# A change to a kernel

A Trainium2 kernel in Tile. Each change is traced through the code before it is run; then its result is given, and at the end why.

## The inputs

The reference program's inputs, by name, type and shape:

~~~text
x: float32 [4, 512, 256]
ctx_2048: float32 [4, 1024, 512]
mask_S_fk1: float32 [512]
mask_S_fk0: float32 [512]
L0_xattn_Wq: float32 [256, 1024]
L0_xattn_Wk: float32 [512, 1024]
L0_xattn_Wv: float32 [512, 1024]
L0_xattn_Wo: float32 [1024, 256]
L0_xattn_bo: float32 [256]
L0_xattn_token_indices_A: int32 [2]
L0_xattn_token_indices_B: int32 [2]
L1_xattn_wq: float32 [256, 256]
L1_xattn_wk: float32 [512, 64]
L1_xattn_wv: float32 [512, 64]
L1_xattn_wo: float32 [256, 256]
L1_xattn_norm_w: float32 [256]
L2_xattn_Wq: float32 [256, 1024]
L2_xattn_Wk: float32 [512, 1024]
L2_xattn_Wv: float32 [512, 1024]
L2_xattn_Wo: float32 [1024, 256]
L2_xattn_bo: float32 [256]
L2_xattn_token_indices_A: int32 [2]
L2_xattn_token_indices_B: int32 [2]
L3_xattn_Wq: float32 [256, 1024]
L3_xattn_Wk: float32 [512, 1024]
L3_xattn_Wv: float32 [512, 1024]
L3_xattn_Wo: float32 [1024, 256]
L3_xattn_bo: float32 [256]
L3_xattn_token_indices_A: int32 [2]
L3_xattn_token_indices_B: int32 [2]
~~~

## The kernel

This version passes the check below.

~~~python
from contextlib import ExitStack
import concourse.bass as bass
import concourse.tile as tile
from concourse import mybir
from concourse.masks import make_identity
from concourse._compat import with_exitstack
FP = mybir.dt.float32
BF = mybir.dt.bfloat16
I32 = mybir.dt.int32
AF = mybir.ActivationFunctionType
ALU = mybir.AluOpType
AX = mybir.AxisListType
PSUM = bass.MemoryType.PSUM
P = 128
B, S, C = 4, 512, 256
T, CT = 1024, 512
NI = S // P
NT = T // P
KC = C // P
KT = CT // P
EPS = 1e-5
SUPPRESS = 20.0
class Group:
    def __init__(self, **kw):
        self.__dict__.update(kw)
        self.masked = self.l != 1
        self.rows = [slice(64 * j, 64 * (j + 1)) for j in range(2)]
        self.name = f"{self.l}_{self.b}_{self.u}"
def units(b):
    out = []
    for l in range(4):
        for u in range(8):
            out.append(
                Group(l=l, b=b, u=u, p=u, r=u // 2, h=u % 2, first=u == 0, last=u == 7)
            )
    return out
TURNS = (
    "0000000011000010101010110000000011000001010101010100101011111100"
    "1101010101010101011011111001010101001100010100111111110011111111"
)
def order():
    streams = [units(0) + units(2), units(1) + units(3)]
    return [streams[int(s)].pop(0) for s in TURNS]
@with_exitstack
def kernel_body(ctx: ExitStack, tc: tile.TileContext, a: dict, out: bass.AP):
    nc = tc.nc
    def pool(name, **kw):
        return ctx.enter_context(tc.tile_pool(name=name, bufs=1, **kw))
    sb = pool("sb")
    ps = pool("ps", space=PSUM)
    def t_(shape, tag, name, bufs=1, dtype=FP):
        return sb.tile(shape, dtype, tag=tag, name=name, bufs=bufs)
    ps_all = ps.tile([P, 4, 1024], FP, tag="ps", name="ps")
    places = [0, 1, 2, 3]
    class Place:
        def __init__(self):
            self.n = places.pop(0)
            self.ap = ps_all[:, self.n, :]
        def back(self):
            places.append(self.n)
    st_all = t_([P, 2, NT + 1, 2 * S], "st", "st")
    def st_slot(n):
        return st_all[:, n // (NT + 1), n % (NT + 1), :]
    ctx.enter_context(tc.manual_schedule())
    ident = t_([P, P], "ident", "ident")
    make_identity(nc, ident)
    ones = t_([P, P], "ones", "ones")
    nc.vector.memset(ones, 1.0)
    eps = t_([P, 1], "eps", "eps")
    nc.vector.memset(eps, EPS)
    sel = t_([P, 4, 32], "sel", "sel")
    nc.vector.tensor_copy(
        sel, ident.rearrange("p (g d) -> p g d", d=32)[:, :, 16:17].to_broadcast([P, 4, 32])
    )
    def one_row(j):
        t = ident[:, j : j + 1]
        return t
    part = t_([P, 5], "part", "part")
    for n in range(3):
        nc.vector.tensor_tensor(part[:, n : n + 1], one_row(n), one_row(3 + n), ALU.add)
        nc.vector.tensor_tensor(part[:, n : n + 1], part[:, n : n + 1], one_row(64 + n), ALU.add)
        nc.vector.tensor_tensor(part[:, n : n + 1], part[:, n : n + 1], one_row(67 + n), ALU.add)
    for n in range(2):
        nc.vector.reduce_sum(part[:, 3 + n : 4 + n], ident[:, 3 * n : 3 * n + 3], axis=AX.X)
        rest = t_([P, 1], "rest", f"rest{n}")
        nc.vector.reduce_sum(rest, ident[:, 64 + 3 * n : 64 + 3 * n + 3], axis=AX.X)
        nc.vector.tensor_tensor(part[:, 3 + n : 4 + n], part[:, 3 + n : 4 + n], rest, ALU.add)
    aug_q = t_([P, S], "aug_q", "aug_q", dtype=BF)
    aug_k = {}
    MASKED = (0, 2, 3)
    NX = 4 * len(MASKED)
    FAR = 4.0 * T
    rank = t_([P, NX], "rank", "rank")
    key_rows = {}
    def order_keys():
        tok_i = t_([P, NX], "tok_i", "tok_i", dtype=I32)
        for i, l in enumerate(MASKED):
            for j, n in enumerate("AB"):
                at = 4 * i + 2 * j
                (nc.sync, nc.scalar, nc.gpsimd)[i].dma_start(
                    out=tok_i[:, at : at + 2],
                    in_=a[f"L{l}_xattn_token_indices_{n}"].partition_broadcast(P),
                )
        def room(n, k=NX):
            return st_slot(17)[:, n * 256 : n * 256 + k]
        def square(n):
            return room(n, NX * NX).rearrange("p (j i) -> p j i", i=NX)
        def of_j(t):
            return t.rearrange("p (j o) -> p j o", o=1).to_broadcast([P, NX, NX])
        def of_i(t):
            return t.rearrange("p (o i) -> p o i", o=1).to_broadcast([P, NX, NX])
        tok, valid, first, far = (t_([P, NX], n, n) for n in ("tok", "valid", "first", "far"))
        pos, key = t_([P, NT], "pos", "pos"), t_([P, NT], "key", "key")
        col, some = t_([P, 1], "col", "col"), t_([P, 4], "some", "some")
        before = square(0)
        nc.gpsimd.iota(
            before, pattern=[[1, NX], [-1, NX]], base=0, channel_multiplier=0,
            allow_small_or_imprecise_dtypes=True,
        )
        nc.gpsimd.iota(
            pos, pattern=[[P, NT]], base=0, channel_multiplier=1, allow_small_or_imprecise_dtypes=True
        )
        nc.vector.tensor_copy(tok, tok_i)
        nc.vector.tensor_scalar(far, tok, 0.0, float(T), ALU.is_lt, ALU.mult)
        nc.vector.tensor_tensor(tok, tok, far, ALU.add)
        nc.vector.tensor_scalar(valid, tok, 0.0, None, ALU.is_ge)
        nc.vector.scalar_tensor_tensor(valid, tok, float(T), valid, ALU.is_lt, ALU.mult)
        same = square(1)
        nc.vector.tensor_tensor(same, of_j(tok), of_i(tok), ALU.is_equal)
        nc.vector.scalar_tensor_tensor(same, before, 0.5, same, ALU.is_gt, ALU.mult)
        nc.vector.tensor_reduce(first, same, AX.X, ALU.max)
        nc.vector.scalar_tensor_tensor(first, first, 0.5, valid, ALU.is_lt, ALU.mult)
        nc.vector.tensor_tensor(same, of_j(tok), of_i(tok), ALU.is_gt)
        nc.vector.tensor_tensor(same, same, of_i(first), ALU.mult)
        nc.vector.reduce_sum(rank, same, axis=AX.X)
        nc.vector.reduce_sum(some[:, 0:1], first, axis=AX.X)
        nc.vector.tensor_tensor(far, tok, rank, ALU.subtract)
        nc.vector.scalar_tensor_tensor(far, far, -FAR, first, ALU.add, ALU.mult)
        nc.vector.tensor_scalar(far, far, FAR, None, ALU.add)
        nc.vector.tensor_copy(col, pos[:, 0:1])
        nc.vector.tensor_scalar(pos, pos, some[:, 0:1], None, ALU.subtract)
        beyond = room(2, NT * NX).rearrange("p (t j) -> p t j", j=NX)
        nc.vector.tensor_tensor(
            beyond, pos.rearrange("p (t o) -> p t o", o=1).to_broadcast([P, NT, NX]),
            far.rearrange("p (o j) -> p o j", o=1).to_broadcast([P, NT, NX]), ALU.is_ge,
        )
        nc.vector.reduce_sum(key, beyond, axis=AX.X)
        nc.vector.tensor_tensor(key, key, pos, ALU.add)
        nc.vector.tensor_scalar(far, rank, col, None, ALU.is_equal)
        nc.vector.tensor_tensor(far, far, first, ALU.mult)
        nc.vector.tensor_tensor(far, far, tok, ALU.mult)
        nc.vector.reduce_sum(some[:, 1:2], far, axis=AX.X)
        nc.vector.tensor_scalar(some[:, 2:3], pos[:, 0:1], 0.0, None, ALU.is_ge)
        nc.vector.scalar_tensor_tensor(
            key[:, 0:1], key[:, 0:1], some[:, 2:3], some[:, 1:2], ALU.mult, ALU.add
        )
        for b in range(B):
            key_rows[b] = t_([P, NT], f"key_rows{b}", f"key_rows{b}", dtype=I32)
            nc.vector.tensor_scalar(key_rows[b], key, float(T * b), None, ALU.add)
        nc.vector.scalar_tensor_tensor(rank, rank, 1.0, valid, ALU.add, ALU.mult)
        nc.vector.tensor_scalar(rank, rank, 1.0, None, ALU.subtract)
    def load_masks():
        def st_tile(name, shape, _n=[8]):
            _n[0] += 1
            return st_slot(_n[0])[:, 0 : shape[1]]
        m = st_tile("mask", (P, S))
        nc.vector.memset(m, 0.0)
        for j in range(2):
            for n, name in enumerate(("mask_S_fk1", "mask_S_fk0")):
                nc.sync.dma_start(
                    out=m[64 * j + 3 * n : 64 * j + 3 * n + 3, :], in_=a[name].partition_broadcast(3)
                )
        nc.vector.tensor_scalar(m, m, 1.0, SUPPRESS, ALU.subtract, ALU.mult)
        total = st_tile("mask_total", (P, S))
        nc.vector.memset(total, 0.0)
        for n in range(3):
            low = st_tile(f"mask_bf{n}", (P, S)).bitcast(BF)[:, 0:S]
            nc.vector.tensor_copy(low, m)
            wide = st_tile(f"mask_wide{n}", (P, S))
            nc.vector.tensor_copy(wide, low)
            nc.vector.scalar_tensor_tensor(
                total, wide, part[:, n : n + 1], total, ALU.mult, ALU.add
            )
            if n < 2:
                nc.vector.tensor_tensor(m, m, wide, ALU.subtract)
        nc.vector.tensor_copy(aug_q, total)
    def make_keys():
        key = st_slot(15)[:, 0:P]
        nc.gpsimd.iota(
            key, pattern=[[1, P]], base=0, channel_multiplier=0, allow_small_or_imprecise_dtypes=True
        )
        for i, l in enumerate(MASKED):
            at = []
            for j in range(2):
                t = st_slot(15 + i // 2)[:, (1 + 2 * (i % 2) + j) * P : (2 + 2 * (i % 2) + j) * P]
                one, two = (rank[:, 4 * i + 2 * j + n : 4 * i + 2 * j + n + 1] for n in range(2))
                nc.vector.tensor_scalar(t, key, one, None, ALU.is_equal)
                nc.vector.scalar_tensor_tensor(t, key, two, t, ALU.is_equal, ALU.max)
                at.append(t)
            nc.vector.scalar_tensor_tensor(at[0], at[1], 0.5, at[0], ALU.is_lt, ALU.mult)
            nc.vector.tensor_scalar(at[0], at[0], part[:, 3:4], None, ALU.mult)
            aug_k[l] = t_([P, P], f"aug_k{l}", f"aug_k{l}", dtype=BF)
            nc.vector.scalar_tensor_tensor(
                aug_k[l], at[1], part[:, 4:5], at[0], ALU.mult, ALU.add
            )
    columns = {}
    def load_column(name):
        t = t_([P, KC], "col" + name, "col" + name)
        nc.sync.dma_start(out=t, in_=a[name].rearrange("(k p) -> p k", p=P))
        columns[name] = t
    xs, ctx_t = {}, {}
    def new_state(l, b):
        xs[l, b] = t_([P, KC, S], "x", f"x_{l}_{b}", bufs=5)
        return xs[l, b]
    def load_parts(b, first):
        at_slot = [-1]
        def raw_tile(name, shape):
            if not first:
                return t_(list(shape), "stage", name)
            at_slot[0] += 1
            return st_slot(at_slot[0]).rearrange("p (i c) -> p i c", i=shape[1])
        def part_x():
            raw = raw_tile(f"xraw{b}", (P, NI, C))
            nc.sync.dma_start(out=raw, in_=a["x"][b].rearrange("(i p) c -> p i c", p=P))
            def rest():
                x = new_state(0, b)
                w = Place()
                m = w.ap
                for kc in range(KC):
                    for i in range(NI):
                        nc.tensor.transpose(
                            m[:, kc * S + i * P : kc * S + (i + 1) * P],
                            raw[:, i, kc * P : (kc + 1) * P], ident,
                        )
                return lambda: (nc.scalar.copy(x, m.rearrange("p (k q) -> p k q", q=S)), w.back())
            return rest
        def part_ctx(n):
            if n == 0:
                ctx_t[b] = t_([P, KT, T], "ctx", f"ctx{b}", bufs=3)
            raw = raw_tile(f"craw_{b}_{n}", (P, 2, CT))
            for i in range(2):
                nc.gpsimd.indirect_dma_start(
                    out=raw[:, i, :], out_offset=None,
                    in_=a["ctx_2048"].rearrange("b t c -> (b t) c"),
                    in_offset=bass.IndirectOffsetOnAxis(
                        ap=key_rows[b][:, 2 * n + i : 2 * n + i + 1], axis=0
                    ),
                )
            def rest():
                w = Place()
                m = w.ap
                for k in range(KT):
                    for i in range(2):
                        nc.tensor.transpose(
                            m[:, (2 * k + i) * P : (2 * k + i + 1) * P],
                            raw[:, i, k * P : (k + 1) * P], ident,
                        )
                def evacuate():
                    nc.scalar.copy(
                        ctx_t[b][:, :, 2 * n * P : 2 * (n + 1) * P],
                        m.rearrange("p (k q) -> p k q", q=2 * P),
                    )
                    w.back()
                return evacuate
            return rest
        context = [lambda n=n: part_ctx(n) for n in range(4)]
        return [part_x] + context if first else context + [part_x]
    def w_tile(g, n, kk, bufs):
        return t_([P, kk, P], f"w{n}", f"w{n}_{g.name}", bufs=bufs)
    def load_k(g):
        if g.masked or g.first:
            g.wk = load_kv(g, "k")
    def load_kv(g, n):
        w = w_tile(g, n, KT, 2)
        if g.masked:
            nc.sync.dma_start(
                out=w,
                in_=a[f"L{g.l}_xattn_W{n}"][:, g.p * P : (g.p + 1) * P].rearrange("(k p) c -> p k c", p=P),
            )
        else:
            nc.gpsimd.memset(w, 0.0)
            for k in range(KT):
                nc.sync.dma_start(
                    out=w[:, k, :].rearrange("p (g d) -> p g d", d=32)[:, :, 0:16],
                    in_=a[f"L1_xattn_w{n}"][k * P : (k + 1) * P, :].rearrange("p (g d) -> p g d", d=16),
                )
        return w
    def load_qvo(g):
        if g.masked or g.first:
            g.wv = load_kv(g, "v")
        if g.masked:
            cols = slice(g.p * P, (g.p + 1) * P)
            g.wq = w_tile(g, "q", KC, 2)
            nc.sync.dma_start(
                out=g.wq, in_=a[f"L{g.l}_xattn_Wq"][:, cols].rearrange("(k p) c -> p k c", p=P)
            )
            g.wo = t_([P, C], "wo", f"wo_{g.name}", bufs=5)
            nc.sync.dma_start(out=g.wo, in_=a[f"L{g.l}_xattn_Wo"][cols, :])
        elif g.h == 0:
            g.wq = w_tile(g, "q", KC, 2)
            nc.gpsimd.memset(g.wq, 0.0)
            for k in range(KC):
                nc.sync.dma_start(
                    out=g.wq[:, k, :].rearrange("p (g d) -> p g d", d=32)[:, :, 0:16],
                    in_=a["L1_xattn_wq"][k * P : (k + 1) * P, :].rearrange(
                        "p (g r d) -> p g r d", r=4, d=16
                    )[:, :, g.r, :],
                )
        else:
            g.wo = t_([P, C], "wo", f"wo_{g.name}", bufs=5)
            nc.gpsimd.memset(g.wo, 0.0)
            for i in range(4):
                at = 64 * i + 16 * g.r
                nc.sync.dma_start(out=g.wo[32 * i : 32 * i + 16, :], in_=a["L1_xattn_wo"][at : at + 16, :])
    gq = {}
    def k_half(g, n):
        if not g.masked:
            return k_grouped(g, n)
        if n == 0:
            g.kt = t_([P, T], "kt", f"kt_{g.name}", bufs=2)
        w = Place()
        m = w.ap[:, 0:512]
        for k in range(KT):
            nc.tensor.matmul(
                m, lhsT=g.wk[:, k, :], rhs=ctx_t[g.b][:, k, n * 512 : (n + 1) * 512],
                start=(k == 0), stop=(k == KT - 1),
            )
        return lambda: (nc.scalar.copy(g.kt[:, n * 512 : (n + 1) * 512], m), w.back())
    def k_grouped(g, h):
        if h == 0:
            g.kts = [t_([P, T // 2], f"kt1{i}", f"kt1{i}_{g.name}") for i in range(2)]
            g.kt = g.kts[0]
        w = Place()
        m = w.ap[:, 0:512]
        for k in range(KT):
            for odd in range(2):
                nc.tensor.matmul(
                    m[64 * odd : 64 * (odd + 1), :], lhsT=g.wk[:, k, 64 * h : 64 * (h + 1)],
                    rhs=ctx_t[g.b][:, k, :].rearrange("p (i e q) -> p e i q", e=2, q=P)[:, odd],
                    start=(k == 0), stop=(k == KT - 1),
                )
        return lambda: (nc.scalar.copy(g.kts[h], m), w.back())
    def v_half(g, n):
        if n == 0:
            g.v = t_([P, NT, P], "v" if g.masked else "v1", f"v_{g.name}", bufs=2 if g.masked else 1)
        w = Place()
        m = w.ap[:, 0:512]
        for t in range(4):
            for k in range(KT):
                nc.tensor.matmul(
                    m[:, t * P : (t + 1) * P],
                    lhsT=ctx_t[g.b][:, k, (4 * n + t) * P : (4 * n + t + 1) * P], rhs=g.wv[:, k, :],
                    start=(k == 0), stop=(k == KT - 1),
                )
        def evacuate():
            nc.scalar.copy(g.v[:, 4 * n : 4 * n + 4, :], m.rearrange("p (t q) -> p t q", q=P))
            w.back()
            if not g.masked:
                v = g.v.rearrange("p t (g d) -> p t g d", d=32)
                nc.vector.memset(v[:, 4 * n : 4 * n + 4, :, 16:17], 1.0)
        return evacuate
    def project_q(g):
        if g.masked:
            g.qt = t_([P, S], "qt", f"qt_{g.name}", bufs=2)
        else:
            g.qts = [t_([P, S], f"qt1{i}", f"qt1{i}_{g.name}") for i in range(2)]
            g.qt = g.qts[0]
        x = xs[g.l, g.b] if g.masked else gq[g.b, "xn"]
        w = Place()
        m = w.ap[:, 0:S]
        for k in range(KC):
            nc.tensor.matmul(m, lhsT=g.wq[:, k, :], rhs=x[:, k, :], start=(k == 0), stop=(k == KC - 1))
        def evacuate():
            if g.masked:
                nc.scalar.mul(g.qt, m, 0.125)
            else:
                for h in range(2):
                    here, there = (slice(64 * i, 64 * (i + 1)) for i in (h, 1 - h))
                    nc.scalar.mul(g.qts[h][here, :], m[here, :], 0.25)
                    nc.sync.dma_start(out=g.qts[h][there, :], in_=g.qts[h][here, :])
            w.back()
        return evacuate
    def reciprocal_rows(out_, in_, room):
        turned = room[:, 0:S]
        short = t_([P, S // 32, 1], "short", f"short{len(turns)}")
        turns.append(0)
        nc.vector.transpose(turned, in_)
        nc.vector.reciprocal(short, turned.rearrange("p (c r) -> p c r", r=32)[:, :, 0:1])
        nc.vector.transpose(
            out_.rearrange("p (c r) -> p c r", r=32), short.to_broadcast([P, S // 32, 32])
        )
    turns = []
    def norm_square(b):
        gq[b, "xn"] = t_([P, KC, S], "xn", f"xn{b}")
        nc.scalar.activation(gq[b, "xn"], xs[1, b], AF.Square)
    def rms_norm(b, room):
        x, xn, nw = xs[1, b], gq[b, "xn"], columns["L1_xattn_norm_w"]
        w = Place()
        m = w.ap[:, 0:S]
        for k in range(KC):
            nc.tensor.matmul(m, lhsT=ones, rhs=xn[:, k, :], start=(k == 0), stop=(k == KC - 1))
        def evacuate():
            inv = t_([P, S], "stage", f"inv{b}")
            nc.scalar.activation(inv, m, AF.Sqrt, bias=eps, scale=1.0 / C)
            w.back()
            reciprocal_rows(inv, inv, room)
            for k in range(KC):
                nc.vector.scalar_tensor_tensor(
                    xn[:, k, :], x[:, k, :], nw[:, k : k + 1], inv, ALU.mult, ALU.mult
                )
        return evacuate
    def scores_grouped(g, between):
        for i in range(NT // 2):
            ws = [Place(), Place()]
            for odd in range(2):
                for j in range(2):
                    rows = slice(64 * odd + 32 * j, 64 * odd + 32 * (j + 1))
                    nc.tensor.matmul(
                        ws[odd].ap[:, j * S : (j + 1) * S], lhsT=g.kt[rows, i * P : (i + 1) * P],
                        rhs=g.qt[rows, :], start=True, stop=True,
                    )
            for odd in range(2):
                keep_logits(g, 2 * i + odd, ws[odd])
            if between:
                between.pop(0)()
    def keep_logits(g, t, w):
        nc.scalar.copy(g.st[t], w.ap)
        w.back()
        if t:
            nc.vector.tensor_tensor(g.mx, g.st[0] if t == 1 else g.mx, g.st[t], ALU.max)
    def scores(g, between):
        g.st = [st_slot((NT + 1) * g.ring + t) for t in range(NT)]
        g.mx = st_slot((NT + 1) * g.ring + NT)
        if not g.masked:
            return scores_grouped(g, between)
        for t in range(NT):
            w = Place()
            m = w.ap
            keys = slice(t * P, (t + 1) * P)
            for j in range(2):
                nc.tensor.matmul(
                    m[:, j * S : (j + 1) * S], lhsT=g.kt[g.rows[j], keys], rhs=g.qt[g.rows[j], :],
                    start=True, stop=t > 0,
                )
            if t == 0:
                for j in range(2):
                    nc.tensor.matmul(
                        m[:, j * S : (j + 1) * S], lhsT=aug_k[g.l][g.rows[j], keys],
                        rhs=aug_q[g.rows[j], :], start=False, stop=True,
                    )
            keep_logits(g, t, w)
    def attend(g, blocks=range(NT)):
        if blocks[0] == 0:
            g.place = Place()
            g.po, g.psum = g.place.ap[:, 0:S], g.place.ap[:, S : 2 * S]
        for t in blocks:
            for j in range(2):
                rows = g.rows[j]
                if not g.masked:
                    rows = slice(64 * g.h + 32 * j, 64 * g.h + 32 * (j + 1))
                at, first, last = rows, 0, NT - 1
                if not g.masked:
                    at = slice(64 * (t % 2) + 32 * j, 64 * (t % 2) + 32 * (j + 1))
                    first, last = t % 2, NT - 2 + t % 2
                nc.tensor.matmul(
                    g.po[at, :], lhsT=g.v[:, t, rows], rhs=g.st[t][:, j * S : (j + 1) * S],
                    start=(t == first), stop=(t == last),
                )
    def keep_out(g):
        if g.h == 0:
            gq[g.b, "o"] = t_([P, S], "o1", f"o1_{g.name}")
        half = gq[g.b, "o"][64 * g.h : 64 * (g.h + 1), :]
        nc.scalar.copy(half, g.po[0:64, :])
        nc.vector.tensor_tensor(half, half, g.po[64:128, :], ALU.add)
        if g.h == 0:
            g.place.back()
    def sums(g):
        if g.masked:
            for j in range(2):
                nc.tensor.matmul(
                    g.psum[g.rows[j], :], lhsT=ones[:, 0:64], rhs=g.acc[:, j * S : (j + 1) * S],
                    start=True, stop=True,
                )
        else:
            nc.tensor.matmul(
                g.psum, lhsT=sel.rearrange("p g d -> p (g d)"), rhs=gq[g.b, "o"], start=True, stop=True
            )
    def max_rows(g):
        g.mcol = t_([P, 2 * NI], "mcol", f"mcol_{g.name}", bufs=2)
        w = Place()
        m = w.ap
        for n in range(2 * NI):
            nc.tensor.transpose(m[:, n * P : (n + 1) * P], g.mx[:, n * P : (n + 1) * P], ident)
        nc.vector.tensor_reduce(g.mcol, m.rearrange("p (n k) -> p n k", k=P), AX.X, ALU.max)
        w.back()
    def max_rows_turned(g):
        g.mcol = t_([P, 2 * NI], "mcol", f"mcol_{g.name}", bufs=2)
        quarter = t_([P, 32], "quarter", f"quarter_{g.name}")
        half = t_([64, 32], "half", f"half_{g.name}")
        nc.vector.tensor_reduce(
            quarter, g.mx.rearrange("p (b x) -> p b x", x=32), AX.X, ALU.max, apply_transpose=True
        )
        nc.vector.tensor_tensor(half, quarter[0:64, :], quarter[64:128, :], ALU.max)
        of = half.rearrange("x (c h) -> x h c", h=4)
        for h in range(4):
            nc.vector.tensor_tensor(
                g.mcol[32 * h : 32 * (h + 1), :], of[0:32, h, :], of[32:64, h, :], ALU.max
            )
    def max_everywhere(g):
        g.mb_place = Place()
        g.mb = g.mb_place.ap
        for n in range(2 * NI):
            nc.tensor.transpose(
                g.mb[:, n * P : (n + 1) * P], g.mcol[:, n : n + 1].to_broadcast([P, P]), ident
            )
    def exponentials(g, t):
        st = g.st[t]
        nc.vector.tensor_tensor(st, st, g.mb, ALU.subtract)
        if t == NT - 1:
            g.mb_place.back()
        nc.scalar.activation(st, st, AF.Exp)
        if not g.masked or t == 0:
            return
        g.acc = g.mx
        if t < g.now:
            running_sum(g, t)
    def attend_last(g):
        g.place = Place()
        g.po, g.psum = g.place.ap[:, 0:S], g.place.ap[:, S : 2 * S]
        parts_of = [g.st[t] for t in range(g.now, NT)] + [g.acc]
        def add(n):
            for j in range(2):
                nc.tensor.matmul(
                    g.psum[g.rows[j], :], lhsT=ones[:, 0:64], rhs=parts_of[n][:, j * S : (j + 1) * S],
                    start=(n == 0), stop=(n == NT - g.now),
                )
        for t in range(NT):
            for j in range(2):
                nc.tensor.matmul(
                    g.po[g.rows[j], :], lhsT=g.v[:, t, g.rows[j]], rhs=g.st[t][:, j * S : (j + 1) * S],
                    start=(t == 0), stop=(t == NT - 1),
                )
            if t >= g.now:
                add(t - g.now)
        add(NT - g.now)
    def running_sum(g, t):
        nc.gpsimd.tensor_tensor(g.acc, g.st[0] if t == 1 else g.acc, g.st[t], ALU.add)
    def rest_of_sum(g, behind):
        if g.now < NT:
            gate = t_([P, 1], "gate", f"gate_{g.name}")
            nc.gpsimd.tensor_copy(gate, behind.mx[:, 0:1])
        for t in range(g.now, NT):
            running_sum(g, t)
    def normalise(g):
        if not g.masked and g.h == 0:
            return
        g.ot = t_([P, S], "ot", f"ot_{g.name}")
        reciprocal_rows(g.ot, g.psum, g.mx)
        nc.vector.tensor_tensor(g.ot, g.po if g.masked else gq[g.b, "o"], g.ot, ALU.mult)
        g.place.back()
    def project_out(g):
        if not g.masked and g.h == 0:
            return
        x, acc = xs[g.l, g.b], xs.get((g.l + 1, g.b))
        opens = acc is None
        if opens:
            acc = new_state(g.l + 1, g.b)
        w = Place()
        m = w.ap
        for k in range(KC):
            nc.tensor.matmul(
                m[:, k * S : (k + 1) * S], lhsT=g.wo[:, k * P : (k + 1) * P], rhs=g.ot,
                start=True, stop=True,
            )
        y = m.rearrange("p (k q) -> p k q", q=S)
        if opens and g.masked:
            bo = columns[f"L{g.l}_xattn_bo"]
            for k in range(KC):
                nc.vector.scalar_tensor_tensor(
                    acc[:, k, :], y[:, k, :], bo[:, k : k + 1], x[:, k, :], ALU.add, ALU.add
                )
        else:
            nc.vector.tensor_tensor(acc, y, x if opens else acc, ALU.add)
        w.back()
    def store(b):
        x = xs[4, b]
        o = t_([P, NI, C], "stage", f"out{b}")
        w = Place()
        m = w.ap
        for i in range(NI):
            for k in range(KC):
                nc.tensor.transpose(
                    m[:, i * C + k * P : i * C + (k + 1) * P], x[:, k, i * P : (i + 1) * P], ident
                )
        nc.scalar.copy(o, m.rearrange("p (i c) -> p i c", c=C))
        w.back()
        nc.sync.dma_start(out=out[b].rearrange("(i p) c -> p i c", p=P), in_=o)
    groups = order()
    place = {(g.l, g.b, g.u): n for n, g in enumerate(groups) if g is not None}
    def at(n):
        return groups[n] if 0 <= n < len(groups) else None
    def share(g):
        if not g.masked and not g.first:
            head = groups[place[1, g.b, 0]]
            g.kt, g.v = head.kts[g.h], head.v
            if g.h == 1:
                g.qt = groups[place[1, g.b, g.u - 1]].qts[1]
    parts = {}
    for b in range(B):
        first = place[0, b, 0]
        for n, part_of in enumerate(load_parts(b, first == 0)):
            parts.setdefault(-3 if first == 0 else first - 7 + n, []).append(part_of)
    for n in range(-3, len(groups) + 3):
        g, g1, g2 = at(n), at(n - 1), at(n - 2)
        soon, next_ = at(n + 2), at(n + 1)
        rests = []
        def start_parts():
            rests.extend(p() for p in parts.get(n, ()))
        if n > -3:
            start_parts()
        if n == -3:
            order_keys()
            start_parts()
            load_k(at(0))
            load_qvo(at(0))
            load_k(at(1))
            load_masks()
            make_keys()
            g0 = at(0)
            items = list(rests)
            items[1:1] = [lambda: project_q(g0)]
            items[4:4] = [lambda: k_half(g0, 0)]
            for w in items + [lambda: k_half(g0, 1)]:
                w()()
        if n == 0:
            for l in (0, 2, 3):
                load_column(f"L{l}_xattn_bo")
            load_column("L1_xattn_norm_w")
        if n < 0:
            if n == -1:
                load_k(at(2))
                load_qvo(at(1))
            continue
        def load_weights():
            if at(n + 3):
                load_k(at(n + 3))
            if soon:
                load_qvo(soon)
        if n > 0:
            load_weights()
        kk, vv, qq, norm, last = [], [], [], [], []
        if soon and (soon.masked or soon.first):
            kk = [(3.4, lambda h=h: k_half(soon, h)) for h in range(2)]
        if next_ and (next_.masked or next_.first):
            vv = [(3.6, lambda h=h: v_half(next_, h)) for h in range(2)]
        if next_ and (next_.masked or next_.h == 0):
            qq = [(1.7, lambda: project_q(next_))]
        if next_ and not next_.masked and next_.first:
            norm = [(1.7, lambda: rms_norm(next_.b, st_slot((NT + 1) * ((n - 1) % 2) + NT)))]
        raw = [(1.0, rest) for rest in rests]
        if n == 0:
            kk = [(3.4, lambda h=h: k_half(next_, h)) for h in range(2)] + kk
        has_y = g2 and (g2.masked or g2.h == 1)
        late_sum = g and g1 and g1.masked and g1.now < NT
        between, cover, behind, after = [], [], [], []
        if n == 0:
            cover = [(3.6, lambda h=h: v_half(g, h)) for h in range(2)]
        if g1 and g1.masked:
            if late_sum:
                between = [lambda t=t: attend(g1, range(t, t + 1)) for t in range(3)]
                cover = [(2.6, lambda: attend(g1, range(3, 6 if not has_y else NT)))]
                if not has_y:
                    behind = [(1.7, lambda: attend(g1, range(6, NT)))]
            else:
                cover = [(6.9, lambda: attend(g1) if g else attend_last(g1))]
            if g:
                (vv if late_sum and len(vv) == 2 else behind).insert(
                    1 if late_sum and len(vv) == 2 else 0, (0.9, lambda: sums(g1))
                )
        elif g1:
            cover = [(3.5, lambda: (attend(g1), lambda: keep_out(g1))[1])] + (kk or vv)[:1]
            kk, vv = (kk[1:], vv) if kk else (kk, vv[1:])
            if g1.h == 1:
                if has_y:
                    last = [(0.4, lambda: sums(g1))]
                else:
                    behind = [(0.9, lambda: sums(g1))]
        if has_y:
            behind.append((1.7, lambda: project_out(g2)))
        if norm:
            after = after + kk + vv[:-1] + norm + raw + vv[-1:] + last + qq
        else:
            after = qq + after + kk + raw + vv + last
        def run(items):
            for _, w in items:
                done = w()
                if callable(done):
                    done()
        if g:
            g.ring = n % 2
            g.now = 4 if not next_ else NT if next_.masked else 5
            share(g)
            scores(g, between)
            if g1 and g1.masked:
                rest_of_sum(g1, g)
        run(cover)
        if g:
            turned = g.masked and g1 and g1.masked and has_y
            (max_rows_turned if turned else max_rows)(g)
        run(behind)
        if norm:
            norm_square(next_.b)
        if g:
            max_everywhere(g)
        events = [(0.4 + 1.13 * t, lambda t=t: exponentials(g, t)) for t in range(NT)] if g else []
        now = 0.0
        for us, w in after:
            done = w()
            now += us
            if callable(done):
                while events and events[0][0] < now:
                    events.pop(0)[1]()
                done()
        for _, e in events:
            e()
        if g1:
            normalise(g1)
        if n == 0:
            load_weights()
        if g2 and g2.l == 3 and g2.last:
            store(g2.b)
def kernel(**inputs):
    import numpy as _np
    import concourse.bacc as _bacc
    import concourse.tile as _tile
    from concourse import mybir as _mybir
    from concourse.bass_utils import run_bass_kernel_spmd as _run
    nc = _bacc.Bacc("TRN2", target_bir_lowering=False, num_devices=1)
    arrays, args = {}, {}
    for name, value in inputs.items():
        v = _np.ascontiguousarray(value)
        arrays[f"in_{name}_dram"] = v
        args[name] = nc.dram_tensor(
            f"in_{name}_dram", v.shape, _mybir.dt.from_np(v.dtype), kind="ExternalInput"
        ).ap()
    out = nc.dram_tensor("out_0_dram", (B, S, C), _mybir.dt.float32, kind="ExternalOutput").ap()
    with _tile.TileContext(nc) as tc:
        kernel_body(tc, args, out)
    r = _run(nc, [arrays], core_ids=[0])
    return r.results[0]["out_0_dram"]
~~~

## The check

Each version is built for the chip and then run in the instruction-level simulator with its race detector on. The run must end, and the outputs must be finite and agree with the reference within bounds. A version can fail by a data race, a semaphore race, a deadlock, NaN or inf, wrong values, a read of memory that it has not written, or a refusal by the build. The simulator fills memory that was never written with NaN and refuses most reads of bytes that still belong to an earlier tile. Tile gives a tile its slot at its first write; tiles of one tag take their slots in the order in which the code first writes them, while other ready work may be reordered; a deadlock over slots is found when the kernel is built.

## Change 1, to the kernel above

~~~diff
--- before.py
+++ after.py
@@ -72,6 +72,11 @@
     nc.vector.tensor_copy(
         sel, ident.rearrange("p (g d) -> p g d", d=32)[:, :, 16:17].to_broadcast([P, 4, 32])
     )
+    row16 = t_([P, 2], "row16", "row16")
+    nc.vector.reduce_sum(
+        row16[:, 0:1], ident.rearrange("p (g d) -> p g d", d=32)[:, :, 16], axis=AX.X
+    )
+    nc.vector.tensor_scalar(row16[:, 1:2], row16[:, 0:1], -1.0, None, ALU.mult)
     def one_row(j):
         t = ident[:, j : j + 1]
         return t
@@ -339,19 +344,30 @@
                     rhs=ctx_t[g.b][:, k, :].rearrange("p (i e q) -> p e i q", e=2, q=P)[:, odd],
                     start=(k == 0), stop=(k == KT - 1),
                 )
-        return lambda: (nc.scalar.copy(g.kts[h], m), w.back())
+        return lambda: (
+            nc.scalar.activation(g.kts[h], m, AF.Identity, bias=row16[:, 0:1]), w.back()
+        )
     def v_half(g, n):
+        v_begin(g, n)
+        return v_end(g, n)
+    def v_begin(g, n):
         if n == 0:
             g.v = t_([P, NT, P], "v" if g.masked else "v1", f"v_{g.name}", bufs=2 if g.masked else 1)
-        w = Place()
-        m = w.ap[:, 0:512]
-        for t in range(4):
+        g.v_place = Place()
+        v_quarter(g, n, 0)
+    def v_quarter(g, n, half):
+        m = g.v_place.ap[:, 0:512]
+        for t in range(2 * half, 2 * half + 2):
             for k in range(KT):
                 nc.tensor.matmul(
                     m[:, t * P : (t + 1) * P],
                     lhsT=ctx_t[g.b][:, k, (4 * n + t) * P : (4 * n + t + 1) * P], rhs=g.wv[:, k, :],
                     start=(k == 0), stop=(k == KT - 1),
                 )
+    def v_end(g, n):
+        v_quarter(g, n, 1)
+        w = g.v_place
+        m = w.ap[:, 0:512]
         def evacuate():
             nc.scalar.copy(g.v[:, 4 * n : 4 * n + 4, :], m.rearrange("p (t q) -> p t q", q=P))
             w.back()
@@ -411,18 +427,41 @@
         return evacuate
     def scores_grouped(g, between):
         for i in range(NT // 2):
-            ws = [Place(), Place()]
-            for odd in range(2):
-                for j in range(2):
-                    rows = slice(64 * odd + 32 * j, 64 * odd + 32 * (j + 1))
-                    nc.tensor.matmul(
-                        ws[odd].ap[:, j * S : (j + 1) * S], lhsT=g.kt[rows, i * P : (i + 1) * P],
-                        rhs=g.qt[rows, :], start=True, stop=True,
-                    )
-            for odd in range(2):
-                keep_logits(g, 2 * i + odd, ws[odd])
             if between:
                 between.pop(0)()
+            for odd, w in enumerate(logits_pair(g, i)):
+                if i == 0 and odd == 0:
+                    nc.scalar.copy(g.mx, w.ap)
+                else:
+                    nc.vector.tensor_tensor(g.mx, g.mx, w.ap, ALU.max)
+                w.back()
+    def logits_pair(g, i):
+        ws = [Place(), Place()]
+        for odd in range(2):
+            for j in range(2):
+                rows = slice(64 * odd + 32 * j, 64 * odd + 32 * (j + 1))
+                nc.tensor.matmul(
+                    ws[odd].ap[:, j * S : (j + 1) * S], lhsT=g.kt[rows, i * P : (i + 1) * P],
+                    rhs=g.qt[rows, :], start=True, stop=True,
+                )
+        return ws
+    def lower_queries(g):
+        w = Place()
+        m = w.ap[:, 0:S]
+        for n in range(NI):
+            for c in range(4):
+                column = NI * (c % 2) + n
+                nc.tensor.matmul(
+                    m[32 * c : 32 * (c + 1), n * P : (n + 1) * P],
+                    lhsT=g.mcol[:, column : column + 1].to_broadcast([P, 32]), rhs=ident,
+                    start=True, stop=True,
+                )
+        nc.vector.scalar_tensor_tensor(g.qt, m, row16[:, 1:2], g.qt, ALU.mult, ALU.add)
+        w.back()
+    def exponentials_pair(g, i):
+        for odd, w in enumerate(logits_pair(g, i)):
+            nc.scalar.activation(g.st[2 * i + odd], w.ap, AF.Exp)
+            w.back()
     def keep_logits(g, t, w):
         nc.scalar.copy(g.st[t], w.ap)
         w.back()
@@ -519,7 +558,7 @@
         if t == NT - 1:
             g.mb_place.back()
         nc.scalar.activation(st, st, AF.Exp)
-        if not g.masked or t == 0:
+        if t == 0:
             return
         g.acc = g.mx
         if t < g.now:
@@ -545,12 +584,6 @@
         add(NT - g.now)
     def running_sum(g, t):
         nc.gpsimd.tensor_tensor(g.acc, g.st[0] if t == 1 else g.acc, g.st[t], ALU.add)
-    def rest_of_sum(g, behind):
-        if g.now < NT:
-            gate = t_([P, 1], "gate", f"gate_{g.name}")
-            nc.gpsimd.tensor_copy(gate, behind.mx[:, 0:1])
-        for t in range(g.now, NT):
-            running_sum(g, t)
     def normalise(g):
         if not g.masked and g.h == 0:
             return
@@ -661,27 +694,28 @@
         if n == 0:
             kk = [(3.4, lambda h=h: k_half(next_, h)) for h in range(2)] + kk
         has_y = g2 and (g2.masked or g2.h == 1)
-        late_sum = g and g1 and g1.masked and g1.now < NT
         between, cover, behind, after = [], [], [], []
         if n == 0:
             cover = [(3.6, lambda h=h: v_half(g, h)) for h in range(2)]
+        grouped = g and not g.masked
+        if grouped:
+            vv = [
+                (1.8, lambda h=h, of=of: of(next_, h)) for h in range(len(vv)) for of in (v_begin, v_end)
+            ]
         if g1 and g1.masked:
-            if late_sum:
-                between = [lambda t=t: attend(g1, range(t, t + 1)) for t in range(3)]
-                cover = [(2.6, lambda: attend(g1, range(3, 6 if not has_y else NT)))]
-                if not has_y:
-                    behind = [(1.7, lambda: attend(g1, range(6, NT)))]
+            if grouped:
+                between = [lambda t=t: attend(g1, range(t, t + 2)) for t in range(0, NT, 2)]
             else:
                 cover = [(6.9, lambda: attend(g1) if g else attend_last(g1))]
             if g:
-                (vv if late_sum and len(vv) == 2 else behind).insert(
-                    1 if late_sum and len(vv) == 2 else 0, (0.9, lambda: sums(g1))
-                )
+                behind = [(0.9, lambda: sums(g1))]
         elif g1:
-            cover = [(3.5, lambda: (attend(g1), lambda: keep_out(g1))[1])] + (kk or vv)[:1]
-            kk, vv = (kk[1:], vv) if kk else (kk, vv[1:])
+            cover = [(3.5, lambda: (attend(g1), lambda: keep_out(g1))[1])]
+            if not grouped:
+                cover = cover + (kk or vv)[:1]
+                kk, vv = (kk[1:], vv) if kk else (kk, vv[1:])
             if g1.h == 1:
-                if has_y:
+                if has_y and not grouped:
                     last = [(0.4, lambda: sums(g1))]
                 else:
                     behind = [(0.9, lambda: sums(g1))]
@@ -698,11 +732,9 @@
                     done()
         if g:
             g.ring = n % 2
-            g.now = 4 if not next_ else NT if next_.masked else 5
+            g.now = NT if next_ else 4
             share(g)
             scores(g, between)
-            if g1 and g1.masked:
-                rest_of_sum(g1, g)
         run(cover)
         if g:
             turned = g.masked and g1 and g1.masked and has_y
@@ -710,9 +742,23 @@
         run(behind)
         if norm:
             norm_square(next_.b)
-        if g:
+        events = []
+        if grouped:
+            lower_queries(g)
+            if g1:
+                normalise(g1)
+            pairs = [(1.5 + 2.2 * i, lambda i=i: exponentials_pair(g, i)) for i in range(NT // 2)]
+            items, after, now = after, [], 0.0
+            for us, w in items:
+                while pairs and pairs[0][0] <= now:
+                    after.append((0.9, pairs.pop(0)[1]))
+                    now += 0.9
+                after.append((us, w))
+                now += us
+            after.extend((0.9, pair) for _, pair in pairs)
+        elif g:
             max_everywhere(g)
-        events = [(0.4 + 1.13 * t, lambda t=t: exponentials(g, t)) for t in range(NT)] if g else []
+            events = [(0.4 + 1.13 * t, lambda t=t: exponentials(g, t)) for t in range(NT)]
         now = 0.0
         for us, w in after:
             done = w()
@@ -723,7 +769,7 @@
                 done()
         for _, e in events:
             e()
-        if g1:
+        if g1 and not grouped:
             normalise(g1)
         if n == 0:
             load_weights()
~~~

### Trace

1. The hunks in order.
   - `row16` is a new [128,2] tile: column 0 marks partitions with p%32==16, column 1 is its negative.
   - `k_grouped` evacuates through `AF.Identity` with bias `row16[:, 0:1]`.
   - `v_half` is split into `v_begin`, `v_quarter` and `v_end`, with one Place held between them.
   - `scores_grouped` no longer fills `g.st`. It only builds `g.mx` out of PSUM. `logits_pair` holds the matmuls.
   - `lower_queries` writes `g.qt` in place. `exponentials_pair` recomputes the logits from `g.kt` and `g.qt` and writes `g.st`.
   - `rest_of_sum` is removed, and `g.now` becomes NT, or 4 for the last group.
   - The driver changes `between`, `cover`, `behind` and `vv`, moves `normalise(g1)` forward for grouped units, and interleaves the pairs into `after`.

2. Is `row16` legal and right? `ident` viewed as "p (g d)" at d=16 gives [128,4]. Summed along X, partitions 16, 48, 80 and 112 get 1 and the rest 0. It is written before any use. The activation computes func(scale*in+bias), so K row 16 of each 32-group becomes 0+1, since `load_kv` memsets the weights and fills only 0:16. Correct.

3. Does `lower_queries` subtract the right maximum? For c=3, n=2: column = 4*1+2 = 6, output partitions 96:128, columns 256:384. `scores` uses rows 64*odd+32*j, so c=3 is odd=1, j=1, and `mcol` column 6 is block 6 of `g.mx`, that is j=1, queries 256:384. lhsT is a broadcast [128,32] and rhs is `ident`, so each output row is that column transposed. `scalar_tensor_tensor` has one PSUM tensor and one SBUF tensor plus a [P,1] scalar, which is legal. Q row 16 was 0 and becomes minus the maximum; K row 16 is 1. The arithmetic closes.

4. Are there enough Places? With `g1` masked and `g` grouped, `attend(g1)` holds one and `logits_pair` takes two, three of four. In `after`, `normalise(g1)` has returned its Place, and an open `v_begin` plus a pair again makes three. `project_out(g2)` in `behind` adds one to the Place of `g1`. No pop from an empty list.

5. Does removing `rest_of_sum` lose terms? With `g.now` = NT, `exponentials` adds t=1..7 in order. The last group has `now` = 4, and `attend_last` sums st[4..7] plus acc, five parts with stop at n==4. Complete. Grouped units take their sum from the ones column of V, and `sums` reads `gq[..., "o"]`.

6. `g.kt` is now read late, in `exponentials_pair`. Can a new head's `k_half(soon)` claim kt10/kt11 (bufs=1) first? Decoding TURNS, stream 0 indices 8..15 (layer 1, batch 0) fall at n=10,11,12,13,15,17,19,21. The layer 1 heads are at n=10, 32, 66 and 91, and the last units at n=21, 49, 80 and 107. A head's K is made at n-2 = 8, 30, 64, 89, never during another batch's layer 1. K closes.

7. `g.qt` is also read late. Who next claims its slot? `project_q` for a grouped h==0 unit makes
   `g.qts = [t_([P, S], f"qt1{i}", ...) for i in range(2)]`
   with the default `bufs=1`, and its `evacuate` writes both: `nc.scalar.mul(g.qts[h][here, :], m[here, :], 0.25)` for h=0 and 1. The driver calls it one unit ahead: `if next_ and (next_.masked or next_.h == 0)`.
   Take n=10: g is u=0 and next_ is u=1, so `qq` is empty. No conflict.
   Take n=11: g is u=1, h=1. `share` sets `g.qt = groups[place[1, g.b, g.u - 1]].qts[1]`, the current holder of tag qt11. next_ at n=12 is u=2, h=0, so `qq` holds `project_q(u2)`.

8. What order does `after` take at n=11? There is no `norm`, so `after = qq + ...`. The interleave starts with now=0.0 and pairs[0][0] = 1.5. The test `1.5 <= 0.0` is false, so `(1.7, project_q)` is appended first. Then now=1.7 and pair 0 goes in, and pairs 1, 2 and 3 later still. The code order is therefore: matmuls of `project_q(u2)`; `scalar.mul` into new qt10 and new qt11 with their DMAs; then `logits_pair(g, 0..3)` reading the old qt11 tile through `rhs=g.qt[rows, :]`.

9. Could something let the new write through? The new qt11 tile takes its slot at its first write, which needs the old tile released. Its release depends on all its accessors, including the 16 later matmuls of `exponentials_pair`. Follow the queues under `manual_schedule`. ScalarE waits at the mul into new qt11. TensorE can issue pair 0, but the exps that drain it stand behind that mul, and ScalarE is strict FIFO by the Trainium skill's PSUM page. `ps_all` has four Places: one is held by `project_q` and two by pair 0, so the pairs cannot all run before an exp. Release needs pair 3, pair 3 needs exps, and the exps stand behind the mul. This is a cycle.

10. Did the old order have it? There `g.qt` was last read in `scores(g, between)`, before `after` began, so release came before `project_q`. The change alone adds the late reads. The same pattern returns at n=33 only if n=34 were grouped h=0; it is stream 0 layer 3, masked, so n=11 is the clear case. One occurrence suffices.

11. Do the other tags fail earlier? `v1` is written for heads only at n=9, 31, 65 and 90, clear of older readers. `st` slots of ring n%2 were last read by the attend of n-2, done in iteration n-1. `row16` adds only a few bytes. Nothing earlier appears.

12. Weighing: the arithmetic, Places and K/V slots close. The single-buffered qt11 slot is requested at n=11 before its old tile's last reads in program order, and those reads cannot pass the waiting write. That does not depend on timing, so the forecast is a slot deadlock, likely reported while the kernel is built.

Verdict before the run: it deadlocks (chance of passing: 4 in 100).

### Result

The version deadlocked.

~~~text
DeadlockException: Deadlock detected!
Tile qt11_1_0_2_2197 (needed by I-2202, InstActivation from kernel.py::395) is waiting for a slot of tag 'qt11' of pool 'sb' (bufs=1); all of that tag's slots are held by qt11_1_0_0_1994.
If the tiles on a line above must be live at the same time, raise bufs= for their tag or give some of them another tag.
  line 793, in kernel: with _tile.TileContext(nc) as tc:
~~~

## Trying a fix

Step 9 already found this cycle. The waiting InstActivation I-2202 is the `nc.scalar.mul` of `project_q` at n=11; it wants tag 'qt11' (bufs=1), held by qt11_1_0_0_1994, which the four late `logits_pair` calls still read. The queries for the next unit must follow those pairs.

~~~diff
--- before.py
+++ after.py
@@ -749,5 +749,5 @@
                 normalise(g1)
             pairs = [(1.5 + 2.2 * i, lambda i=i: exponentials_pair(g, i)) for i in range(NT // 2)]
-            items, after, now = after, [], 0.0
+            items, after, now = [w for w in after if w not in qq], [], 0.0
             for us, w in items:
                 while pairs and pairs[0][0] <= now:
@@ -756,5 +756,5 @@
                 after.append((us, w))
                 now += us
-            after.extend((0.9, pair) for _, pair in pairs)
+            after.extend([(0.9, pair) for _, pair in pairs] + qq)
         elif g:
             max_everywhere(g)
~~~

In every grouped unit `project_q` now comes after pair 3, so all matmuls on the old qt11 tile and the exps that free their Places precede the waiting `nc.scalar.mul`. No SBUF is added, and `project_q` takes one Place after the pairs and `v_end` have returned theirs. The next unit's scores still follow its queries. What remains is a second fault that the build stopped short of, in the untried recomputed logits or their numbers. Chance of passing: 83 in 100.

The patched version passed the check.

The pass shows that it is enough for the late reads to precede `project_q`; the patched version was not run on a chip. The patch cures the fault but over-orders: a masked `next_` also loses its early `project_q`, although `qt` has `bufs=2`.

## Why change 1 failed

A slot of a tag is free for a new tile only after the last access to the old tile in it; a write that waits for it, in front of work that this access needs on a queue that `manual_schedule` keeps in code order, closes a cycle. The rule comes from how Tile hands out slots, together with ScalarE's code order under `manual_schedule`. Before the change the last read of `g.qt` stood in `scores`, ahead of everything in `after`.

On a chip. The build stops while the instructions are being ordered, so no program exists and nothing reaches a chip.

The trace in hindsight. Steps 7, 8 and 9 decide the case and hold, and the forecast was right in kind and place. Recounted from `TURNS`, the units of layer 1, batch 0 stand at n=10, 11, 12, 13, 15, 17, 19 and 21, and in no batch is a grouped h == 1 unit followed directly by a grouped h == 0 unit except at n=11. The arithmetic and the Places of steps 2 to 5 are supported by the patched version, which keeps those lines and passes.

To carry over. When a change moves accesses to a tile to a later point, list every call in between that makes a new tile of its tag, and run the scheduling lists by hand at each place where a new tile needs the slot that the old one still holds.
